# A change to a kernel

A Trainium2 kernel in raw Bass. Each change is traced through the code before it is run; then its result is given, and at the end why.

## The kernel

This version passes the check below.

~~~python
from contextlib import ExitStack
import concourse.bass as bass
from concourse import mybir
P = 128
B = 32
HALVES = 2
W = HALVES * B
WSCALE = 256.0
UNROLL = 7
XFIRST = 3
DT = 0.01
HALF = 0.5 * DT
EPS = 0.08
ALPHA = 0.7
BETA = 0.8
CLAMP = 20.0
X = HALF * EPS * BETA
GAM = DT * EPS / 6.0
E_SHARE = 1 + 2 * (1 - X) + 2 * (1 - X + X * X) + (1 - 2 * X + 2 * X**2 - 2 * X**3)
P_OF_P0 = 1.0 - GAM * E_SHARE * BETA
P_CONST = GAM * E_SHARE * ALPHA
P_OF_Q = [GAM * (1 - 2 * X + 2 * X**2 - 2 * X**3), GAM * (2 - 2 * X + 2 * X**2), GAM * (2 - 2 * X), GAM]
STEP = [HALF, HALF, DT, DT / 6.0]
UNIT = [WSCALE / s for s in STEP]
SHIFT = [0.0, 1.0, 1.0, 2.0 / 3.0]
BASE_OF_E = [0.0, -HALF * HALF * EPS, -DT * HALF * EPS * (1 - X), -DT * DT * EPS / 6 * (1 - X + X * X)]
BASE_OF_P0 = [UNIT[s] * (-STEP[s] - BETA * BASE_OF_E[s]) for s in range(4)]
BASE_CONST = [UNIT[s] * ALPHA * BASE_OF_E[s] for s in range(4)]
BASE_OF_Q = [
    [],
    [UNIT[1] * (1 - HALF * HALF * EPS)],
    [UNIT[2] * (1 + DT * HALF * EPS * X), UNIT[2] * -DT * HALF * EPS],
    [UNIT[3] * (-1 / 3 - DT * DT * EPS / 6 * X * X), UNIT[3] * (1 / 3 + DT * DT * EPS / 6 * X),
     UNIT[3] * (2 / 3 - DT * DT * EPS / 6)],
]
SELF = [1 + HALF, SHIFT[1] + HALF, SHIFT[2] + DT, SHIFT[3] + 1 / 3 + DT / 6]
def build(nc, x_in, cond_in, wih_in, whh_in, biases_in, coup_in, fbias_in, out):
    f32 = mybir.dt.float32
    f16 = mybir.dt.float16
    ALU = mybir.AluOpType
    ACT = mybir.ActivationFunctionType
    T = x_in.shape[1]
    N3 = wih_in.shape[2]
    ND = coup_in.shape[2]
    ctx = ExitStack()
    with ctx:
        def sb(name, shape, dt=f32):
            return ctx.enter_context(nc.sbuf_tensor(name, shape, dt))
        def pb(name):
            return ctx.enter_context(nc.psum_tensor(name, [P, 512], f32))
        def sem(name):
            return ctx.enter_context(nc.semaphore(name))
        x = sb("x", [P, T * W])
        xhl = sb("xhl", [P, T * 2 * W], f16)
        outb = sb("outb", [P, T * W])
        wih = sb("wih", [P, 2, N3])
        whh = sb("whh", [P, 2, N3])
        coup = sb("coup", [P, 2, ND])
        fbias = sb("fbias", [P, HALVES])
        brow = sb("brow", [P, N3])
        wih1, wih2 = sb("wih1", [P, 2, N3], f16), sb("wih2", [P, 2, N3], f16)
        whh1, whh2 = sb("whh1", [P, 2, N3], f16), sb("whh2", [P, 2, N3], f16)
        cp1, cp2 = sb("cp1", [P, 2, ND], f16), sb("cp2", [P, 2, ND], f16)
        bsp = sb("bsp", [P, N3], f16)
        pick_both, pick_ih, pick_hh = sb("pick_both", [P, B], f16), sb("pick_ih", [P, B], f16), sb("pick_hh", [P, B], f16)
        h, h1, h2 = sb("h", [P, W]), sb("h1", [P, W], f16), sb("h2", [P, W], f16)
        tr, tz, z, n = sb("tr", [P, W]), sb("tz", [P, W]), sb("z", [P, W]), sb("n", [P, W])
        rh, npre, dhn, zd = sb("rh", [P, W]), sb("npre", [P, W]), sb("dhn", [P, W]), sb("zd", [P, W])
        qraw = sb("qraw", [P, W])
        q = [sb(f"q{s}", [P, W]) for s in range(4)]
        p0, praw = sb("p0", [P, W]), sb("praw", [P, W])
        t1, t2 = sb("t1", [P, W], f16), sb("t2", [P, W], f16)
        sq, cub = sb("sq", [P, W]), sb("cub", [P, W])
        xb, drive = sb("xb", [P, W]), sb("drive", [P, W])
        sdrive, sdrive1 = sb("sdrive", [P, W]), sb("sdrive1", [P, W])
        sp0 = {s: sb(f"sp0_{s}", [P, W]) for s in (2, 3)}
        sq0 = {s: sb(f"sq0_{s}", [P, W]) for s in (2, 3)}
        base = [[sb(f"base{s}_{r}", [P, W]) for r in range(s + 1)] for s in range(4)]
        pq0 = sb("pq0", [P, W])
        pacc0 = sb("pacc0", [P, W])
        pacc = [sb(f"pacc_{r}", [P, W]) for r in range(3)]
        ps_first, ps_other = pb("ps_c_first"), pb("ps_c_other")
        ps_c = [ps_first, ps_other, ps_other, ps_other]
        ps_r, ps_z, ps_h, ps_i = pb("ps_r"), pb("ps_z"), pb("ps_h"), pb("ps_i")
        t32, q_act = pb("t32")[:, 0:W], pb("q_act")[:, 0:W]
        ld_x0, ld_x, ld_coup, ld_b, ld_state, ld_fb = (sem(k) for k in (
            "ld_x0", "ld_x", "ld_coup", "ld_b", "ld_state", "ld_fb"))
        ld_wih, ld_whh = [sem(f"ld_wih{k}") for k in range(2)], [sem(f"ld_whh{k}") for k in range(2)]
        brow_zero, picks, picks0, tables = sem("brow_zero"), sem("picks"), sem("picks0"), sem("tables")
        hi_x0, hi_wih, hi_whh, hi_coup, hi_b, hi_h = (sem(k) for k in ("hi_x0", "hi_wih", "hi_whh", "hi_coup", "hi_b", "hi_h"))
        lo_x0, lo_wih, lo_whh, lo_coup, lo_b, lo_h = (sem(k) for k in ("lo_x0", "lo_wih", "lo_whh", "lo_coup", "lo_b", "lo_h"))
        g_rz, g_h, g_r, g_rh, g_np, g_n, g_d, g_z, g_zd, g_hn, g_h1, g_xb, g_dr = (
            sem("g0_" + k) for k in ("rz", "h", "r", "rh", "np", "n", "d", "z", "zd", "hn", "h1", "xb", "dr"))
        rh_ready, h2_ready, qraw_ready, p0_ready, seed0_ready = (
            sem(k) for k in ("rh_ready", "h2_ready", "qraw_ready", "p0_ready", "seed0_ready"))
        sdrive_ready = sem("sdrive_ready")
        qact_ready = [sem(f"qact_ready{s}") for s in range(4)]
        seed_ready = [seed0_ready] + [sem(f"seed_ready{s}") for s in range(1, 4)]
        ps_c_open = sem("ps_c_open")
        tr_ready, zpre_ready, tz_ready, z_ready, m_ready, npre_ready, n_ready, dhn_ready, zd_ready, h_ready = (
            sem(k) for k in ("tr_ready", "zpre_ready", "tz_ready", "z_ready", "m_ready", "npre_ready", "n_ready", "dhn_ready",
                             "zd_ready", "h_ready"))
        h1_ready, sdrive0_ready = sem("h1_ready"), sem("sdrive0_ready")
        xlo_ready, xb_ready, drive_ready, xh_ready = (sem(k) for k in ("xlo_ready", "xb_ready", "drive_ready", "xh_ready"))
        sdrive1_ready = sem("sdrive1_ready")
        q_ready = [sem(f"q_ready{s}") for s in range(4)]
        t1_ready = [sem(f"t1_ready{s}") for s in range(4)]
        t32_ready = [sem(f"t32_ready{s}") for s in range(4)]
        t2_ready = [sem(f"t2_ready{s}") for s in range(4)]
        c_ready = [sem(f"c_ready{s}") for s in range(4)]
        sq_ready = [sem(f"sq_ready{s}") for s in range(4)]
        cub_ready = [sem(f"cub_ready{s}") for s in range(4)]
        sp0_ready = {s: sem(f"sp0_ready{s}") for s in (2, 3)}
        sq0_ready = {s: sem(f"sq0_ready{s}") for s in (2, 3)}
        base_ready = [[sem(f"base_ready{s}_{r}") for r in range(s + 1)] for s in range(4)]
        pq0_ready = sem("pq0_ready")
        pacc_ready = [sem(f"pacc_ready{r}") for r in range(3)]
        praw_ready = sem("praw_ready")
        out_ready, stored = sem("out_ready"), sem("stored")
        def at(t, width):
            return bass.ds(t * width, width)
        def xs(t):
            return x[:, at(t, W)]
        def xhi(t):
            return xhl[:, bass.ds(t * 2 * W, W)]
        def xlo(t):
            return xhl[:, bass.ds(t * 2 * W + W, W)]
        def loop(eng, body):
            start = T - 2 - (T - 3) // UNROLL * UNROLL
            for i in range(1, start):
                body(i)
            with eng.Fori(0, (T - 2 - start) // UNROLL) as r:
                i = eng.snap(r * UNROLL + start)
                for j in range(UNROLL):
                    body(i + j)
            body(T - 2, before_last_gru=True)
            body(T - 1, last_gru=True)
            body(T, last=True)
        block = ctx.enter_context(nc.Block())
        @block.sync
        def _(sp):
            sp.dma_start(h[:, :], cond_in).then_inc(ld_state, 16)
            for k in range(2):
                sp.dma_start(wih[:, k, :], wih_in[:, k, :]).then_inc(ld_wih[k], 16)
            for k in range(2):
                sp.dma_start(whh[:, k, :], whh_in[:, k, :]).then_inc(ld_whh[k], 16)
            sp.dma_start(coup[:, :, :], coup_in).then_inc(ld_coup, 16)
            sp.dma_start(x[:, XFIRST * W :], x_in[:, XFIRST:, :].rearrange("p t w -> p (t w)")).then_inc(ld_x, 16)
            def body(k):
                sp.wait_ge(out_ready, k)
                sp.dma_start(out[bass.ds(k - 1, 1), :, :].rearrange("o p w -> p (o w)"), outb[:, at(k - 1, W)]).then_inc(stored, 16)
            with sp.Fori(1, T + 1) as k:
                body(k)
            sp.wait_ge(stored, 16 * T)
        @block.gpsimd
        def _(pool):
            pool.memset(brow[:, :], 0.0).then_inc(brow_zero, 1)
            pool.memset(pick_both[:, :], 1.0).then_inc(picks, 1)
            pool.memset(pick_ih[:, :], 0.0).then_inc(picks0, 1)
            pool.memset(pick_hh[:, :], 0.0).then_inc(picks0, 1)
            pool.wait_ge(picks0, 2)
            for r in (0, 64):
                pool.memset(pick_ih[r : r + 32, :], 1.0).then_inc(picks, 1)
                pool.memset(pick_hh[r + 32 : r + 64, :], 1.0).then_inc(picks, 1)
            pool.wait_ge(g_h1, 1)
            pool.tensor_tensor(h2[:, :], h[:, :], h1[:, :], ALU.subtract).then_inc(h2_ready, 1)
            def body(i, before_last_gru=False, last_gru=False, last=False):
                first = isinstance(i, int) and i == 1
                pool.tensor_tensor(outb[:, at(i - 1, W)], xs(i - 1), h[:, :], ALU.add).then_inc(xh_ready, 1)
                for s in (2, 3):
                    pool.wait_ge(sp0_ready[s], i)
                    pool.tensor_tensor(base[s][0][:, :], sp0[s][:, :], sdrive[:, :], ALU.add).then_inc(base_ready[s][0], 1)
                    pool.wait_ge(sq0_ready[s], i)
                    pool.wait_ge(base_ready[s][0], i)
                    pool.tensor_tensor(base[s][1][:, :], sq0[s][:, :], base[s][0][:, :], ALU.add).then_inc(base_ready[s][1], 1)
                    if s == 2 and not first:
                        prev = outb[:, at(i - 2, W)]
                        pool.tensor_tensor(prev, prev, q[0][:, :], ALU.add).then_inc(out_ready, 1)
                if last:
                    return
                pool.wait_ge(pq0_ready, i)
                pool.tensor_tensor(pacc[0][:, :], pacc0[:, :], pq0[:, :], ALU.add).then_inc(pacc_ready[0], 1)
                pool.wait_ge(n_ready, i)
                pool.tensor_tensor(dhn[:, :], h[:, :], n[:, :], ALU.subtract).then_inc(dhn_ready, 1)
                pool.wait_ge(dhn_ready, i)
                pool.wait_ge(z_ready, i)
                pool.tensor_tensor(zd[:, :], z[:, :], dhn[:, :], ALU.mult).then_inc(zd_ready, 1)
                pool.wait_ge(zd_ready, i)
                pool.tensor_tensor(h[:, :], n[:, :], zd[:, :], ALU.add).then_inc(h_ready, 1)
                pool.wait_ge(h_ready, i)
                pool.wait_ge(xb_ready, i)
                pool.tensor_tensor(drive[:, :], xb[:, :], h[:, :], ALU.add).then_inc(drive_ready, 1)
                if not (before_last_gru or last_gru):
                    pool.tensor_tensor(xlo(i + 2), xs(i + 2), xhi(i + 2), ALU.subtract).then_inc(xlo_ready, 1)
                if not last_gru:
                    pool.wait_ge(h1_ready, i)
                    pool.tensor_tensor(h2[:, :], h[:, :], h1[:, :], ALU.subtract).then_inc(h2_ready, 1)
            loop(pool, body)
            pool.wait_ge(q_ready[0], T + 1)
            pool.wait_ge(xh_ready, T)
            pool.tensor_tensor(outb[:, at(T - 1, W)], outb[:, at(T - 1, W)], q[0][:, :], ALU.add).then_inc(out_ready, 1)
        @block.tensor
        def _(pe):
            r_cols, z_cols, n_cols = 0, HALVES, 2 * HALVES
            def mm(ps, half, w, k, tile, mov, start):
                return pe.matmul(ps[:, half * B : (half + 1) * B], w[:, k, tile * P : (tile + 1) * P], mov,
                                 start=start, stop=True, skip_group_check=True)
            def x_part(ps, first_tile, t, pick):
                for half in range(HALVES):
                    tile = first_tile + half
                    pe.matmul(ps[:, half * B : (half + 1) * B], bsp[:, tile * P : (tile + 1) * P], pick[:, :],
                              start=half == 0, stop=True, skip_group_check=True)
                    for k in range(2):
                        xk = [xhl[:, bass.ds(t * 2 * W + part * W + k * B, B)] for part in range(2)]
                        mm(ps, half, wih1, k, tile, xk[0], False)
                        mm(ps, half, wih2, k, tile, xk[0], False)
                        last = mm(ps, half, wih1, k, tile, xk[1], False)
                return last
            def hn_bias():
                for half in range(HALVES):
                    tile = n_cols + half
                    last = pe.matmul(ps_h[:, half * B : (half + 1) * B], bsp[:, tile * P : (tile + 1) * P], pick_hh[:, :],
                                     start=half == 0, stop=True, skip_group_check=True)
                return last
            def h_part(ps, first_tile, parts=(1, 2)):
                for part in parts:
                    for half in range(HALVES):
                        tile = first_tile + half
                        for k in range(2):
                            if part == 1:
                                mm(ps, half, whh1, k, tile, h1[:, k * B : (k + 1) * B], False)
                                last = mm(ps, half, whh2, k, tile, h1[:, k * B : (k + 1) * B], False)
                            else:
                                last = mm(ps, half, whh1, k, tile, h2[:, k * B : (k + 1) * B], False)
                return last
            pe.wait_ge(picks, 5)
            pe.wait_ge(lo_b, 1)
            for ps in (ps_first, ps_other):
                for half in range(HALVES):
                    pe.matmul(ps[:, half * B : (half + 1) * B], bsp[:, 0:P], pick_both[:, :], start=half == 0, stop=True,
                              skip_group_check=True).then_inc(ps_c_open, 1)
            pe.wait_ge(lo_x0, 1)
            pe.wait_ge(lo_wih, 2)
            x_part(ps_r, r_cols, 0, pick_both)
            x_part(ps_i, n_cols, 0, pick_ih)
            x_part(ps_z, z_cols, 0, pick_both)
            hn_bias()
            pe.wait_ge(lo_whh, 2)
            pe.wait_ge(lo_h, 1)
            h_part(ps_r, r_cols)
            h_part(ps_z, z_cols).then_inc(g_rz, 1)
            h_part(ps_h, n_cols).then_inc(g_h, 1)
            pe.wait_ge(g_z, 1)
            x_part(ps_r, r_cols, 1, pick_both)
            x_part(ps_z, z_cols, 1, pick_both)
            pe.wait_ge(g_np, 1)
            x_part(ps_i, n_cols, 1, pick_ih)
            hn_bias()
            pe.wait_ge(h2_ready, 1)
            h_part(ps_r, r_cols)
            h_part(ps_h, n_cols).then_inc(rh_ready, 1)
            def coupling_hi(ps):
                for half in range(HALVES):
                    for k in range(2):
                        tk = t1[:, k * B : (k + 1) * B]
                        mm(ps, half, cp1, k, half, tk, False)
                        mm(ps, half, cp2, k, half, tk, False)
            def coupling_lo(ps):
                for half in range(HALVES):
                    for k in range(2):
                        last = mm(ps, half, cp1, k, half, t2[:, k * B : (k + 1) * B], False)
                return last
            pe.wait_ge(lo_coup, 1)
            def body(i, before_last_gru=False, last_gru=False, last=False):
                first = isinstance(i, int) and i == 1
                for s in range(4):
                    pe.wait_ge(seed_ready[s], i)
                    pe.wait_ge(t1_ready[s], i)
                    coupling_hi(ps_c[s])
                    pe.wait_ge(t2_ready[s], i)
                    coupling_lo(ps_c[s]).then_inc(c_ready[s], 1)
                    if last:
                        continue
                    if s == 0:
                        h_part(ps_z, z_cols).then_inc(zpre_ready, 1)
                        if not last_gru:
                            pe.wait_ge(tr_ready, i)
                            if not first:
                                pe.wait_ge(xlo_ready, i - 1)
                            x_part(ps_r, r_cols, i + 1, pick_both)
                    if last_gru:
                        continue
                    if s == 1:
                        pe.wait_ge(tz_ready, i)
                        x_part(ps_z, z_cols, i + 1, pick_both)
                    if s == 2:
                        pe.wait_ge(npre_ready, i)
                        x_part(ps_i, n_cols, i + 1, pick_ih)
                        hn_bias()
                    if s == 3:
                        pe.wait_ge(h1_ready, i)
                        h_part(ps_r, r_cols, (1,))
                        h_part(ps_h, n_cols, (1,))
                        pe.wait_ge(h2_ready, i + 1)
                        h_part(ps_r, r_cols, (2,))
                        h_part(ps_h, n_cols, (2,)).then_inc(rh_ready, 1)
            loop(pe, body)
        @block.scalar
        def _(act):
            act.dma_start(x[:, 0 : XFIRST * W], x_in[:, 0:XFIRST, :].rearrange("p t w -> p (t w)")).then_inc(ld_x0, 16)
            act.wait_ge(brow_zero, 1)
            act.dma_start(brow[0:P:32, :], biases_in).then_inc(ld_b, 16)
            act.dma_start(fbias[:, :], fbias_in).then_inc(ld_fb, 16)
            def affine(out_, in_, scale, shift=0.0):
                return act.activation(out_, in_, ACT.Copy, scale=scale, bias=shift)
            def x_and_bias(t):
                for k in range(HALVES):
                    last = act.activation(xb[:, k * B : (k + 1) * B], x[:, bass.ds(t * W + k * B, B)], ACT.Identity,
                                          bias=fbias[:, k : k + 1])
                return last
            act.wait_ge(picks, 1)
            act.activation(tr[:, 0:B], pick_both[:, :], ACT.Tanh).then_inc(tables, 1)
            act.wait_ge(ld_state, 16)
            affine(h1[:, :], h[:, :], 1.0).then_inc(hi_h, 1)
            act.wait_ge(ld_x0, 16)
            xv = x[:, 0 : XFIRST * W].rearrange("p (t w) -> p t w", w=W)
            xhlv = xhl[:, 0 : XFIRST * 2 * W].rearrange("p (t a w) -> p t a w", a=2, w=W)
            affine(xhlv[:, :, 0, :], xv, 1.0).then_inc(hi_x0, 1)
            act.wait_ge(ld_b, 16)
            affine(bsp[:, :], brow[:, :], WSCALE).then_inc(hi_b, 1)
            for k in range(2):
                act.wait_ge(ld_wih[k], 16)
                affine(wih1[:, k, :], wih[:, k, :], WSCALE).then_inc(hi_wih, 1)
            for k in range(2):
                act.wait_ge(ld_whh[k], 16)
                affine(whh1[:, k, :], whh[:, k, :], WSCALE).then_inc(hi_whh, 1)
            act.wait_ge(ld_coup, 16)
            affine(cp1[:, :, :], coup[:, :, :], WSCALE).then_inc(hi_coup, 1)
            act.wait_ge(ld_fb, 16)
            x_and_bias(0).then_inc(g_xb, 1)
            act.wait_ge(g_rz, 1)
            act.activation(tr[:, :], ps_r[:, 0:W], ACT.Tanh, scale=0.5 / WSCALE).then_inc(g_r, 1)
            act.activation(tz[:, :], ps_z[:, 0:W], ACT.Tanh, scale=0.5 / WSCALE).then_inc(g_r, 1)
            act.wait_ge(g_r, 2)
            affine(z[:, :], tz[:, :], 0.5, 0.5).then_inc(g_z, 1)
            act.wait_ge(g_np, 1)
            act.activation(n[:, :], npre[:, :], ACT.Tanh, scale=1.0 / WSCALE).then_inc(g_n, 1)
            act.wait_ge(g_hn, 1)
            affine(h1[:, :], h[:, :], 1.0).then_inc(g_h1, 1)
            act.wait_ge(g_dr, 1)
            affine(sdrive[:, :], drive[:, :], WSCALE).then_inc(sdrive_ready, 1)
            affine(sdrive1[:, :], drive[:, :], WSCALE, BASE_CONST[1]).then_inc(sdrive_ready, 1)
            def body(i, before_last_gru=False, last_gru=False, last=False):
                first = isinstance(i, int) and i == 1
                for s in range(4):
                    act.wait_ge(qact_ready[s], i)
                    act.activation(t1[:, :], q_act, ACT.Tanh).then_inc(t1_ready[s], 1)
                    act.activation(t32, q_act, ACT.Tanh).then_inc(t32_ready[s], 1)
                    if s == 0:
                        act.wait_ge(q_ready[0], i)
                    act.activation(sq[:, :], q_act if s else q[0][:, :], ACT.Square,
                                   scale=(STEP[s] / 3) ** 0.5).then_inc(sq_ready[s], 1)
                    if s == 0:
                        if not last:
                            act.wait_ge(rh_ready, i)
                            act.activation(tr[:, :], ps_r[:, 0:W], ACT.Tanh, scale=0.5 / WSCALE).then_inc(tr_ready, 1)
                        act.wait_ge(p0_ready, i)
                        for r in (2, 3):
                            affine(sp0[r][:, :], p0[:, :], BASE_OF_P0[r], BASE_CONST[r]).then_inc(sp0_ready[r], 1)
                            affine(sq0[r][:, :], q[0][:, :], BASE_OF_Q[r][0]).then_inc(sq0_ready[r], 1)
                    if last:
                        continue
                    if s == 1:
                        affine(pacc0[:, :], p0[:, :], P_OF_P0, P_CONST)
                        affine(pq0[:, :], q[0][:, :], P_OF_Q[0]).then_inc(pq0_ready, 1)
                        act.wait_ge(zpre_ready, i)
                        act.activation(tz[:, :], ps_z[:, 0:W], ACT.Tanh, scale=0.5 / WSCALE).then_inc(tz_ready, 1)
                        act.wait_ge(tz_ready, i)
                        affine(z[:, :], tz[:, :], 0.5, 0.5).then_inc(z_ready, 1)
                        act.wait_ge(npre_ready, i)
                        act.activation(n[:, :], npre[:, :], ACT.Tanh, scale=1.0 / WSCALE).then_inc(n_ready, 1)
                    if s == 2:
                        if first:
                            act.wait_ge(ld_x, 16)
                        if not (before_last_gru or last_gru):
                            affine(xhi(i + 2), xs(i + 2), 1.0)
                        x_and_bias(i).then_inc(xb_ready, 1)
                    if s == 3:
                        if not last_gru:
                            act.wait_ge(h_ready, i)
                            affine(h1[:, :], h[:, :], 1.0).then_inc(h1_ready, 1)
                        act.wait_ge(drive_ready, i)
                        affine(sdrive[:, :], drive[:, :], WSCALE).then_inc(sdrive0_ready, 1)
                        affine(sdrive1[:, :], drive[:, :], WSCALE, BASE_CONST[1]).then_inc(sdrive1_ready, 1)
            loop(act, body)
        @block.vector
        def _(dve):
            def stt(out_, in0, scalar, in1, op0=ALU.mult, op1=ALU.add):
                return dve.scalar_tensor_tensor(out_, in0, scalar, in1, op0, op1)
            def clip(out_, in_):
                return dve.tensor_scalar(out_, in_, CLAMP, -CLAMP, ALU.min, ALU.max)
            def seed_0():
                return stt(ps_c[0][:, 0:W], p0[:, :], BASE_OF_P0[0], sdrive[:, :])
            dve.wait_ge(ld_state, 16)
            dve.tensor_copy(q_act, h[:, :]).then_inc(qact_ready[0], 1)
            dve.tensor_copy(qraw[:, :], h[:, :]).then_inc(qraw_ready, 1)
            dve.tensor_copy(p0[:, :], h[:, :]).then_inc(p0_ready, 1)
            dve.wait_ge(hi_h, 1)
            dve.tensor_tensor(h2[:, :], h[:, :], h1[:, :], ALU.subtract).then_inc(lo_h, 1)
            dve.wait_ge(hi_x0, 1)
            xv = x[:, 0 : XFIRST * W].rearrange("p (t w) -> p t w", w=W)
            xhlv = xhl[:, 0 : XFIRST * 2 * W].rearrange("p (t a w) -> p t a w", a=2, w=W)
            dve.tensor_tensor(xhlv[:, :, 1, :], xv, xhlv[:, :, 0, :], ALU.subtract).then_inc(lo_x0, 1)
            dve.wait_ge(hi_b, 1)
            stt(bsp[64:128, :], brow[64:128, :], WSCALE, bsp[64:128, :], op1=ALU.subtract).then_inc(lo_b, 1)
            for k in range(2):
                dve.wait_ge(hi_wih, k + 1)
                stt(wih2[:, k, :], wih[:, k, :], WSCALE, wih1[:, k, :], op1=ALU.subtract).then_inc(lo_wih, 1)
            for k in range(2):
                dve.wait_ge(hi_whh, k + 1)
                stt(whh2[:, k, :], whh[:, k, :], WSCALE, whh1[:, k, :], op1=ALU.subtract).then_inc(lo_whh, 1)
            dve.wait_ge(hi_coup, 1)
            stt(cp2[:, :, :], coup[:, :, :], WSCALE, cp1[:, :, :], op1=ALU.subtract).then_inc(lo_coup, 1)
            dve.wait_ge(g_h, 1)
            dve.wait_ge(g_r, 2)
            stt(rh[:, :], tr[:, :], 1.0, ps_h[:, 0:W], ALU.add, ALU.mult).then_inc(g_rh, 1)
            dve.wait_ge(g_rh, 1)
            stt(npre[:, :], rh[:, :], 0.5, ps_i[:, 0:W]).then_inc(g_np, 1)
            dve.wait_ge(g_n, 1)
            dve.tensor_tensor(dhn[:, :], h[:, :], n[:, :], ALU.subtract).then_inc(g_d, 1)
            dve.wait_ge(g_d, 1)
            dve.wait_ge(g_z, 1)
            dve.tensor_tensor(zd[:, :], z[:, :], dhn[:, :], ALU.mult).then_inc(g_zd, 1)
            dve.wait_ge(g_zd, 1)
            dve.tensor_tensor(h[:, :], n[:, :], zd[:, :], ALU.add).then_inc(g_hn, 1)
            dve.wait_ge(g_hn, 1)
            dve.wait_ge(g_xb, 1)
            dve.tensor_tensor(drive[:, :], xb[:, :], h[:, :], ALU.add).then_inc(g_dr, 1)
            dve.wait_ge(sdrive_ready, 2)
            dve.wait_ge(ps_c_open, 4)
            seed_0().then_inc(seed0_ready, 1)
            def base_term(s, r, i):
                dve.wait_ge(base_ready[s][r], i)
                return stt(base[s][r + 1][:, :], q[r][:, :], BASE_OF_Q[s][r], base[s][r][:, :]).then_inc(base_ready[s][r + 1], 1)
            def tanh_rest(s, i):
                dve.wait_ge(t32_ready[s], i)
                dve.tensor_tensor(t2[:, :], t32[:, :], t1[:, :], ALU.subtract).then_inc(t2_ready[s], 1)
            def advance(s, i, dst, dst_ready, act_ready):
                dve.wait_ge(c_ready[s], i)
                dve.wait_ge(cub_ready[s], i)
                stt(q_act, ps_c[s][:, 0:W], STEP[s] / WSCALE, cub[:, :], op1=ALU.subtract).then_inc(act_ready, 1)
                stt(dst[:, :], ps_c[s][:, 0:W], STEP[s] / WSCALE, cub[:, :], op1=ALU.subtract).then_inc(dst_ready, 1)
            def cube(s, i):
                dve.wait_ge(sq_ready[s], i)
                dve.wait_ge(q_ready[s], i)
                stt(cub[:, :], sq[:, :], SELF[s], q[s][:, :], ALU.subtract, ALU.mult).then_inc(cub_ready[s], 1)
            def seed(s, i):
                dve.wait_ge(q_ready[s], i)
                dve.wait_ge(base_ready[s][s], i)
                stt(ps_c[s][:, 0:W], q[s][:, :], -SHIFT[s] * UNIT[s], base[s][s][:, :]).then_inc(seed_ready[s], 1)
            def body(i, before_last_gru=False, last_gru=False, last=False):
                first = isinstance(i, int) and i == 1
                dve.wait_ge(qraw_ready, i)
                if first:
                    dve.tensor_copy(q[0][:, :], qraw[:, :]).then_inc(q_ready[0], 1)
                else:
                    clip(q[0][:, :], qraw[:, :]).then_inc(q_ready[0], 1)
                tanh_rest(0, i)
                if not first:
                    dve.wait_ge(sdrive1_ready, i - 1)
                stt(base[1][0][:, :], p0[:, :], BASE_OF_P0[1], sdrive1[:, :]).then_inc(base_ready[1][0], 1)
                cube(0, i)
                base_term(1, 0, i)
                advance(0, i, q[1], q_ready[1], qact_ready[1])
                if not last:
                    dve.wait_ge(tr_ready, i)
                    stt(rh[:, :], tr[:, :], 1.0, ps_h[:, 0:W], ALU.add, ALU.mult).then_inc(m_ready, 1)
                seed(1, i)
                tanh_rest(1, i)
                cube(1, i)
                if not last:
                    dve.wait_ge(m_ready, i)
                    stt(npre[:, :], rh[:, :], 0.5, ps_i[:, 0:W]).then_inc(npre_ready, 1)
                base_term(2, 1, i)
                advance(1, i, q[2], q_ready[2], qact_ready[2])
                base_term(3, 1, i)
                seed(2, i)
                tanh_rest(2, i)
                cube(2, i)
                base_term(3, 2, i)
                if not last:
                    dve.wait_ge(pacc_ready[0], i)
                    stt(pacc[1][:, :], q[1][:, :], P_OF_Q[1], pacc[0][:, :]).then_inc(pacc_ready[1], 1)
                advance(2, i, q[3], q_ready[3], qact_ready[3])
                if not last:
                    dve.wait_ge(pacc_ready[1], i)
                    stt(pacc[2][:, :], q[2][:, :], P_OF_Q[2], pacc[1][:, :]).then_inc(pacc_ready[2], 1)
                seed(3, i)
                tanh_rest(3, i)
                if not last:
                    dve.wait_ge(pacc_ready[2], i)
                    stt(praw[:, :], q[3][:, :], P_OF_Q[3], pacc[2][:, :]).then_inc(praw_ready, 1)
                cube(3, i)
                if not last:
                    dve.wait_ge(praw_ready, i)
                    clip(p0[:, :], praw[:, :]).then_inc(p0_ready, 1)
                advance(3, i, qraw, qraw_ready, qact_ready[0])
                if not last:
                    dve.wait_ge(p0_ready, i + 1)
                    dve.wait_ge(sdrive0_ready, i)
                    seed_0().then_inc(seed0_ready, 1)
            loop(dve, body)
            dve.wait_ge(qraw_ready, T + 1)
            dve.wait_ge(out_ready, T - 1)
            clip(q[0][:, :], qraw[:, :]).then_inc(q_ready[0], 1)
def kernel(x, cond_2048, L0_cond_W_ih, L0_cond_W_hh, L0_cond_b_ih, L0_cond_b_hh, L1_cond_coupling, L1_cond_bias):
    import concourse.bacc as bacc
    import numpy as np
    from concourse.bass_utils import run_bass_kernel_spmd
    def features_first(a):
        a = np.asarray(a)
        return np.ascontiguousarray(np.moveaxis(a.reshape(HALVES, P, *a.shape[1:]), 0, 1))
    x, cond = np.asarray(x), np.asarray(cond_2048)
    nb, T, D = x.shape
    xt = features_first(x.transpose(2, 1, 0))
    arrays = {
        "x": np.ascontiguousarray(xt.transpose(0, 2, 1, 3)).reshape(P, T, W),
        "cond": features_first(cond.T).reshape(P, W),
        "wih": features_first(L0_cond_W_ih),
        "whh": features_first(L0_cond_W_hh),
        "biases": np.stack([L0_cond_b_ih, L0_cond_b_hh] * 2),
        "coup": features_first(np.asarray(L1_cond_coupling).T),
        "fbias": features_first(L1_cond_bias).reshape(P, HALVES),
    }
    nc = bacc.Bacc("TRN2", target_bir_lowering=False, num_devices=1)
    args = [nc.dram_tensor(k + "_dram", a.shape, mybir.dt.from_np(a.dtype), kind="ExternalInput").ap() for k, a in arrays.items()]
    out = nc.dram_tensor("out_dram", (T, P, W), mybir.dt.from_np(np.dtype("float32")), kind="ExternalOutput").ap()
    build(nc, *args, out)
    got = run_bass_kernel_spmd(nc, [{k + "_dram": a for k, a in arrays.items()}], core_ids=[0]).results[0]["out_dram"]
    return np.ascontiguousarray(np.asarray(got).reshape(T, P, HALVES, nb).transpose(3, 0, 2, 1)).reshape(nb, T, D)
~~~

## The check

Each version is built for the chip and then run in the instruction-level simulator with its race detector on. The run must end, and the outputs must be finite and agree with the reference within bounds. A version can fail by a data race, a semaphore race, a deadlock, NaN or inf, wrong values, a read of memory that it has not written, or a refusal by the build. The simulator fills memory that was never written with NaN and refuses most reads of bytes that still belong to an earlier tile.

## Change 1, to the kernel above

~~~diff
--- before.py
+++ after.py
@@ -164,8 +164,13 @@
                 pool.memset(pick_hh[r + 32 : r + 64, :], 1.0).then_inc(picks, 1)
             pool.wait_ge(g_h1, 1)
             pool.tensor_tensor(h2[:, :], h[:, :], h1[:, :], ALU.subtract).then_inc(h2_ready, 1)
+            def add_q0(i):
+                step = outb[:, at(i - 2, W)]
+                pool.tensor_tensor(step, step, q[0][:, :], ALU.add).then_inc(out_ready, 1)
             def body(i, before_last_gru=False, last_gru=False, last=False):
                 first = isinstance(i, int) and i == 1
+                if not (first or last_gru or last):
+                    pool.tensor_tensor(xlo(i + 1), xs(i + 1), xhi(i + 1), ALU.subtract).then_inc(xlo_ready, 1)
                 pool.tensor_tensor(outb[:, at(i - 1, W)], xs(i - 1), h[:, :], ALU.add).then_inc(xh_ready, 1)
                 for s in (2, 3):
                     pool.wait_ge(sp0_ready[s], i)
@@ -173,10 +178,8 @@
                     pool.wait_ge(sq0_ready[s], i)
                     pool.wait_ge(base_ready[s][0], i)
                     pool.tensor_tensor(base[s][1][:, :], sq0[s][:, :], base[s][0][:, :], ALU.add).then_inc(base_ready[s][1], 1)
-                    if s == 2 and not first:
-                        prev = outb[:, at(i - 2, W)]
-                        pool.tensor_tensor(prev, prev, q[0][:, :], ALU.add).then_inc(out_ready, 1)
                 if last:
+                    add_q0(i)
                     return
                 pool.wait_ge(pq0_ready, i)
                 pool.tensor_tensor(pacc[0][:, :], pacc0[:, :], pq0[:, :], ALU.add).then_inc(pacc_ready[0], 1)
@@ -190,8 +193,8 @@
                 pool.wait_ge(h_ready, i)
                 pool.wait_ge(xb_ready, i)
                 pool.tensor_tensor(drive[:, :], xb[:, :], h[:, :], ALU.add).then_inc(drive_ready, 1)
-                if not (before_last_gru or last_gru):
-                    pool.tensor_tensor(xlo(i + 2), xs(i + 2), xhi(i + 2), ALU.subtract).then_inc(xlo_ready, 1)
+                if not first:
+                    add_q0(i)
                 if not last_gru:
                     pool.wait_ge(h1_ready, i)
                     pool.tensor_tensor(h2[:, :], h[:, :], h1[:, :], ALU.subtract).then_inc(h2_ready, 1)
~~~

### Trace

1. Diff by hunk.
 - Hunk 1a defines `add_q0(i)`: Pool does `outb[i-2] += q[0]` and increments `out_ready`.
 - Hunk 1b adds, at the head of Pool's body for i not first, last_gru or last, the write of `xlo(i + 1)` from `xs(i + 1)` and `xhi(i + 1)`, with `xlo_ready` +1.
 - Hunk 2 removes the q[0] addition that sat between `base_ready[2][1]` and the s=3 terms, and puts `add_q0(i)` in the `last` branch.
 - Hunk 3 removes the `xlo(i + 2)` write after `drive`, and puts `add_q0(i)` there when not first.

2. Index coverage of xlo. Steps 0..2 are split up front (`XFIRST = 3`). The old code ran i=1..T-3 and wrote xlo(3)..xlo(T-1). The new code runs i=2..T-2 (before_last_gru is not excluded) and writes xlo(3)..xlo(T-1). It is the same set, T-3 increments in both.

3. Does PE get the right count? PE in body i runs `pe.wait_ge(xlo_ready, i - 1)` and then `x_part(ps_r, r_cols, i + 1, pick_both)`. At i=2 it needs count 1 and xlo(3), and Pool's first increment, in body 2, is xlo(3). At i=9 it needs 8 and xlo(10), and Pool's body 9 makes the eighth. At i=T-2 it needs T-3, met by xlo(T-1). At T-1 PE skips that branch. The values agree.

4. Is `xhi(i + 1)` written before Pool reads it at the head of body i? ACT writes `xhi(i + 2)` in its body i at s=2, just before `x_and_bias(i).then_inc(xb_ready, 1)`. So xhi(i+1) comes from ACT body i-1, ahead of `xb_ready` reaching i-1 on a strict FIFO engine. Pool passed `pool.wait_ge(xb_ready, i)` with value i-1 in its previous body. For i=2, xhi(3) is covered by xb_ready 1. The x data itself is covered by ACT's `act.wait_ge(ld_x, 16)` at body 1, ahead of the same increment. This is closed by the xb_ready wait.

5. Could the later xlo write close a cycle? Pool enters body i after its h2 instruction of body i-1, which needs `h1_ready` i-1 from ACT's s=3. PE's body i-1 already needs `h2_ready` i before it finishes, so PE cannot reach body i earlier than Pool issues that h2. The xlo write then needs nothing further. There is no cycle. Each xlo(t) has its own columns in `xhl`, so no earlier reader is overwritten.

6. Inputs of the moved addition. Its q[0] must be the value of body i. Pool has passed `sq0_ready[2]` and `sq0_ready[3]` at i, whose ACT producers follow ACT's `act.wait_ge(q_ready[0], i)`. The read after write is ordered. outb(i-2) was written by Pool in body i-1, element for element on the same partitions, hence on the same Q7 cores. The Trainium skill warns of Pool reading partitions that a different core wrote in the preceding instruction; here each core reads only its own 16 partitions, and several waited instructions lie between.

7. The other side: what keeps DVE from overwriting q[0] while the moved addition reads it? The next writer is DVE's body i+1: `dve.wait_ge(qraw_ready, i)` (value i+1), then `clip(q[0][:, :], qraw[:, :])`. In the old place the read preceded Pool's s=3 terms, and DVE's `base_term(3, 1, i)` waits `base_ready[3][1]` at i, an increment from a later Pool instruction. That wait covered the read.

8. In the new place the addition follows Pool's `drive` instruction. Later Pool increments are `out_ready` (from the addition itself), `h2_ready` at i+1, then body i+1's `xlo_ready`, `xh_ready` and `base_ready`. Which of them reaches DVE before its clip of body i+1?
 - `out_ready` is waited by SP and by DVE only after the whole loop (`dve.wait_ge(out_ready, T - 1)`).
 - `h2_ready` i+1 is waited by PE at s=3 after `coupling_lo(ps_c[3]).then_inc(c_ready[3], 1)`. What follows is `rh_ready`, which ACT waits in body i+1, giving `tr_ready` i+1. DVE waits that after `advance(0, i+1)`, later than the clip.
 - `base_ready` of body i+1 is likewise waited after the clip.

9. Are there indirect paths through DVE's end of body i? `advance(3, i)` waits `c_ready[3]` i, which needs seed, t1 and t2 from DVE and ACT, with no Pool work past drive. In ACT, t1 of s=3 precedes `h_ready`. Then DVE waits `p0_ready` i+1 (its own) and `sdrive0_ready` i. ACT makes the latter after `act.wait_ge(drive_ready, i)`, and `drive_ready` is incremented by the Pool instruction just before the addition. Thus DVE knows that drive has completed and knows nothing of the addition.

10. Concrete case i=2. Pool: drive (drive_ready=2), then `outb[0] += q[0]`. ACT: sdrive (sdrive0_ready=2). DVE: `seed_0`, then body 3: qraw_ready=3 already holds, and clip writes all of q[0]. The Pool read and the DVE write of q[0] have no semaphore between them. Separate engines are ordered only by semaphores, so this is a write after read with no order. It recurs for every i from 2 to T-1.

11. Does the tail differ? In body T, `add_q0(T)` increments out_ready to T-1 and the final DVE clip waits for T-1, so that one is ordered. SP's count remains T in all, with the last addition after `q_ready[0]` T+1. Stores at step k wait for k in the same sequence, so nothing is lost or hung there.

12. Weighing. The xlo move holds in count, data and liveness. The moved q[0] addition lost the cover that `base_ready[3][1]` gave, and DVE's next `clip(q[0]...)` is unordered with it, first for the pair Pool body 2 / DVE body 3. The missing order is present on every schedule, though values may well come out right by timing. No build rule or cycle comes ahead of it. The forecast is a data race on q0.

Verdict before the run: it fails with a data race (chance of passing: 4 in 100).

### Result

The version failed with a data race.

~~~text
RaceCondition: Single-core race (core 0)
WRITE(q0) without proper synchronization with prior op READ(q0) which is Pool instruction #37, but this WRITE is only synchronized with Pool instructions through #36.
Prior Instruction I-184 :  PL TensorTensor out=[dt.float32@outb_set:R[Pool_tmp_189][[2048, 128], [1, 64]]] in=[dt.float32@outb_set:R[Pool_tmp_189][[2048, 128], [1, 64]], dt.float32@q0_set:[[64, 128], [1, 64]]] op=AluOpType.add  update:S[out_ready]++1
Current Instruction I-3225 : DVE TensorScalarPtr wait:S[qraw_ready]>=R[DVE_tmp_3219] out=[dt.float32@q0_set:[[64, 128], [1, 64]]] in=[dt.float32@qraw_set:[[64, 128], [1, 64]], 20, -20] op0=AluOpType.min reverse0=False op1=AluOpType.max reverse1=False apply_transpose=False is_tensor_scalar_addr=False is_scalar_tensor_tensor=False is_tensor_tensor_scan=False negate_second_output=False  update:S[q_ready0]++1
~~~

## Trying a fix

Steps 7 to 10 found this fault. Pool #37 is the moved addition reading `q0`. The DVE clip knows Pool only through #36, which is `drive`. Body i must supply a wait for `out_ready` at `i - 2` before that clip, which keeps the addition behind `drive`.

~~~diff
--- before.py
+++ after.py
@@ -468,4 +468,5 @@
                     dve.tensor_copy(q[0][:, :], qraw[:, :]).then_inc(q_ready[0], 1)
                 else:
+                    dve.wait_ge(out_ready, i - 2)
                     clip(q[0][:, :], qraw[:, :]).then_inc(q_ready[0], 1)
                 tanh_rest(0, i)
~~~

Pool body i-1 raises `out_ready` to i-2 by the addition itself, so the clip now follows that read. At i=2 the wait is for 0, and at i=T for T-2, made in body T-1. No cycle forms: DVE already depends on that body's `drive`, and the addition waits for nothing more. All increments come from Pool in order. The remaining risks are the extra register value in the loop and a fault hidden behind the first. Chance of passing: 91 in 100.

The patched version passed the check.

The run confirms that a wait on `out_ready` at `i - 2` before the clip removes the race; the patched version was not run on a chip. The patch cures the fault: it waits for the addition itself and keeps it behind `drive`. That #36 is `drive` is inferred from the code's order. The final clip already waits for T-1.

## Why change 1 failed

The deciding rule, from the Trainium skill's page "Trainium Architecture — The Big Picture" and the race message, is that engines run in parallel and are ordered only by semaphores. Before the change, `base_term(3, 1, i)` waited for a Pool increment that came after the read. A chip has the same unordered overwrite, and `outb` could receive the next step's state; how often is not run.

The trace in hindsight. The forecast was right. Steps 8 and 9 decided it, and step 7 correctly named the lost cover.

Recounted: `xlo_ready` gets T-3 increments in both versions, and `add_q0(T)` brings `out_ready` to T-1, so the tail clip is ordered, as step 11 says. The message's register-held operands put the reported pair in the `Fori` part; that fits step 10's body 2 if the loop starts there, but T is not printed. The patched version leaves the moved `xlo` write as it is and passes, which agrees with steps 2 to 5. No second fault showed.

To carry over. When a read is moved later on its engine, list the increments that follow its new place, and the read's own, and check that one reaches the next writer of that buffer before it writes; a wait met by the instruction just ahead of the read does not cover it.
